# A change to a kernel

A Trainium2 kernel in Tile. Each change is traced through the code before it is run; then its result is given, and at the end why.

## The inputs

From the reference program:

~~~python
kernel_name = 'mk_adj_resnorm_d2_adj_64_15752b'
def setup_inputs(seed: int = 0):
    np.random.seed(seed)
    _w = jnp.asarray
    def _rec_inputs():
        import jax
        import jax.numpy as jnp
        _gk = jax.random.key(seed)
        x = -0.0005207 + 1.001 * jax.random.normal(jax.random.fold_in(_gk, 1), (16, 1024, 64), jnp.float32)
        _w = (1.0 + jnp.arange(1024, dtype=jnp.float32)) ** -0.5
        _w = _w / _w.mean()
        _pij = jnp.clip(0.015625 * _w[:, None] * _w[None, :], 0.0, 1.0)
        _a = jax.random.uniform(jax.random.fold_in(_gk, 2), (1024, 1024)) < _pij
        _a = jnp.logical_or(_a, jnp.swapaxes(_a, -1, -2))
        _a = jnp.logical_or(_a, jnp.eye(1024, dtype=bool))
        _af = _a.astype(jnp.float32)
        _af = _af * jax.random.uniform(jax.random.fold_in(_gk, 3), (1024, 1024), jnp.float32, 0.05, 1)
        adj = _af
        return x, adj
    x, adj = _rec_inputs()
    def _L0_gnn_setup():
        import jax, jax.numpy as jnp
        import numpy as np
        B, N, C_IN, C_OUT = (16, 2048, 64, 64)
        key = jax.random.key(seed)
        ks = jax.random.split(key, 7)
        scale = 1.0 / np.sqrt(C_IN)
        return {'x': jax.random.normal(ks[0], (B, N, C_IN), dtype=jnp.float32), 'adj': jax.random.uniform(ks[1], (N, N), dtype=jnp.float32), 'Wq': jax.random.normal(ks[2], (C_OUT, C_IN), dtype=jnp.float32) * scale, 'bq': jax.random.normal(ks[3], (C_OUT,), dtype=jnp.float32) * scale, 'Wk': jax.random.normal(ks[4], (C_OUT, C_IN), dtype=jnp.float32) * scale, 'bk': jax.random.normal(ks[5], (C_OUT,), dtype=jnp.float32) * scale, 'Wv': jax.random.normal(ks[6], (C_OUT, C_IN), dtype=jnp.float32) * scale}
    _L0_gnn_all = _L0_gnn_setup()
    _L0_gnn_in = {k: v for k, v in _L0_gnn_all.items() if k in ('Wq', 'bq', 'Wk', 'bk', 'Wv', )}
    del _L0_gnn_all
    def _L1_gnn_setup():
        import jax, jax.numpy as jnp
        import numpy as np
        B, N, IN_SIZE, K, OUT = (32, 2048, 64, 2, 64)
        NUM_MATRICES = 2 * K + 1
        key = jax.random.key(seed)
        k1, k2, k3, k4 = jax.random.split(key, 4)
        inputs_and_state = jax.random.normal(k1, (B, N, IN_SIZE), dtype=jnp.float32)
        support0 = jax.random.uniform(k2, (N, N), dtype=jnp.float32) / N
        support1 = jax.random.uniform(k3, (N, N), dtype=jnp.float32) / N
        fan_in, fan_out = (IN_SIZE * NUM_MATRICES, OUT)
        std = 1.414 * np.sqrt(2.0 / (fan_in + fan_out))
        weight = jax.random.normal(k4, (fan_in, fan_out), dtype=jnp.float32) * std
        bias = jnp.zeros((OUT,), dtype=jnp.float32)
        return {'inputs_and_state': inputs_and_state, 'support0': support0, 'support1': support1, 'weight': weight, 'bias': bias}
    _L1_gnn_all = _L1_gnn_setup()
    _L1_gnn_in = {k: v for k, v in _L1_gnn_all.items() if k in ('weight', 'bias', )}
    del _L1_gnn_all
    return {
        "x": x,
        "adj": adj,
        "L0_gnn_Wq": _L0_gnn_in["Wq"],
        "L0_gnn_bq": _L0_gnn_in["bq"],
        "L0_gnn_Wk": _L0_gnn_in["Wk"],
        "L0_gnn_bk": _L0_gnn_in["bk"],
        "L0_gnn_Wv": _L0_gnn_in["Wv"],
        "L1_gnn_weight": _L1_gnn_in["weight"],
        "L1_gnn_bias": _L1_gnn_in["bias"],
    }
~~~

## The kernel

This version passes the check below. Parts that the changes do not touch are left out, as marked.

~~~python
from contextlib import ExitStack
import concourse.bass as bass
import concourse.tile as tile
from concourse import mybir
from concourse.bass import ts
from concourse.masks import make_identity
from concourse._compat import with_exitstack
FP = mybir.dt.float32
AF = mybir.ActivationFunctionType
ALU = mybir.AluOpType
AX = mybir.AxisListType
@with_exitstack
def gnn_kernel(
    ctx: ExitStack,
    tc: tile.TileContext,
    x: bass.AP,
    adjT: bass.AP,
    wqT: bass.AP,
    bq: bass.AP,
    wkT: bass.AP,
    bk: bass.AP,
    wvT: bass.AP,
# ... lines 23 to 25 left out
):
    nc = tc.nc
    N, B, C = out.shape
    P = 128
    K8 = N // P
    NP = B // 2
    HP = NP // 2
    H = 512
    G = 16
    EPS = 1e-5
    WARM = 7
    assert 2 * C == P and N == 2 * H and B * C == 2 * H and 2 * K8 == G and B == G
    const = ctx.enter_context(tc.tile_pool(name="const", bufs=1))
    big = ctx.enter_context(tc.tile_pool(name="big", bufs=1))
    small = ctx.enter_context(tc.tile_pool(name="small", bufs=4))
    att = ctx.enter_context(tc.tile_pool(name="att", bufs=2))
    psum = ExitStack()
    pf, pacc, psc = (
        to.enter_context(tc.tile_pool(name=name, bufs=bufs, space=bass.MemoryType.PSUM))
        for to, name, bufs in ((ctx, "pf", 1), (ctx, "pacc", 1), (psum, "psc", 2))
    )
    dram = ctx.enter_context(tc.tile_pool(name="dram", bufs=2, space=bass.MemoryType.DRAM))
    ctx.enter_context(tc.manual_schedule())
    half = [slice(j * C, (j + 1) * C) for j in range(2)]
    f_last = [1]
    def next_tag():
        f_last[0] = 1 - f_last[0]
        return f"f{f_last[0]}"
    def f_tile(name):
        return pf.tile([P, H], FP, tag=next_tag(), name=name)
    def f_other(name):
        return pf.tile([P, H], FP, tag=f"f{1 - f_last[0]}", name=name)
    def sc_tile(name):
        return psc.tile([P, N], FP, tag="sc", name=name)
    xs = big.tile([P, NP, K8, P], FP, tag="xs", name="xs")
    aT = big.tile([P, K8, N], FP, tag="aT", name="aT")
    g2 = const.tile([P, P], FP, tag="g2", name="g2")
    nc.vector.memset(g2, 0.0)
    early = att.tile([P, N], FP, tag="oT", name="early", bufs=1)
    wqk = early[0:C, 0:128].rearrange("p (s c) -> p s c", s=2)
    w1s = early[:, 256:576].rearrange("p (s c) -> p s c", s=5)
    wv2 = const.tile([P, P], FP, tag="wv2", name="wv2")
    nc.vector.memset(wv2, 0.0)
    bks = const.tile([C, 1], FP, tag="bks", name="bks")
    b1r = const.tile([1, C], FP, tag="b1r", name="b1r")
    a_in = adjT.rearrange("(k p) i -> p k i", p=P)
    x_in = x.rearrange("p q k b c -> p q k (b c)")
    def load_x(pairs, ks):
        nc.sync.dma_start(xs[:, pairs, ks], x_in[:, pairs, ks])
    def load_a(ks, r):
        nc.sync.dma_start(aT[:, ks, ts(r, H)], a_in[:, ks, ts(r, H)])
    first = slice(0, 2)
    load_x(first, slice(0, 1))
    load_a(slice(0, 1), 0)
    for k in range(1, K8):
        if k in (1, 2, 4):
            load_x(first, slice(k, 2 * k))
        load_a(slice(k, k + 1), 0)
        if k == 5:
            nc.sync.dma_start(wqk[:, 0], wqT)
            nc.sync.dma_start(wqk[:, 1], wkT)
    nc.sync.dma_start(bks, bk[:, None])
    nc.sync.dma_start(b1r, b1[None, :])
    load_x(slice(2, 4), slice(0, 8))
    for k in (4, 6, 0, 2):
        load_a(slice(k, k + 2), 1)
    for j in range(2):
        nc.sync.dma_start(wv2[half[j], half[j]], wvT)
        nc.sync.dma_start(w1s[half[j]], w1.rearrange("(s c) o -> c s o", c=C))
    for q in (4, 6):
        load_x(slice(q, q + 2), slice(0, 8))
    idle = f_tile("idle")
    for _ in range(WARM):
        nc.tensor.matmul(idle[:, 0:P], g2, g2, start=True, stop=True)
    ident = const.tile([P, P], FP, tag="ident", name="ident")
    make_identity(nc, ident)
    expo = const.tile([P, G], FP, tag="expo", name="expo")
    nc.vector.memset(expo, -0.5)
    ones = const.tile([1, P], FP, tag="ones", name="ones")
    nc.vector.memset(ones, 1.0)
    def centred(w):
        rows, n, _ = w.shape
        s = small.tile([P, n], FP, tag="cs", name="cs")
        nc.vector.tensor_reduce(s[0:rows], w, AX.X, ALU.add)
        nc.vector.scalar_tensor_tensor(
            w, s[0:rows, :, None].to_broadcast([rows, n, C]), -1.0 / C, w, op0=ALU.mult, op1=ALU.add
        )
    w3 = const.tile([P, 3, C], FP, tag="w3", name="w3")
    w24 = const.tile([P, C], FP, tag="w24", name="w24")
    def value_weights():
        for j in range(2):
            centred(wv2[half[j], None, half[j]])
    def mix_weights():
        nc.vector.tensor_add(w24, w1s[:, 2], w1s[:, 4])
        nc.vector.tensor_scalar(w3[:, 0], w24, 2.0, None, op0=ALU.mult)
        nc.vector.tensor_add(w3[:, 1], w1s[:, 1], w1s[:, 3])
        nc.vector.tensor_sub(w3[:, 2], w1s[:, 0], w24)
        for j in range(2):
            nc.vector.tensor_add(w3[half[j], 2], w3[half[j], 2], ident[half[j], half[j]])
        centred(w3)
    UY = big.tile([P, K8, 2 * H], FP, tag="uy", name="UY")
    XB = big.tile([P, K8, 2 * H], FP, tag="xb", name="XB")
    K4 = K8 // 2
    Q = H // 2
    S = big.tile([P, 3, K4, H], FP, tag="s", name="S")
    def a_block(r, c):
        return aT[:, K4 * c : K4 * (c + 1), H * r : H * (r + 1)]
    SIDE = {
        1: a_block(0, 0), 2: a_block(0, 1), 3: S[:, 2], 4: a_block(1, 1),
        5: S[:, 0], 6: S[:, 1], 7: a_block(1, 0),
    }
    def sums_of_adj(*which):
        for n in which:
            out, x, y, op = {
                3: (SIDE[7], SIDE[1], SIDE[7], ALU.subtract),
                2: (SIDE[6], SIDE[4], SIDE[7], ALU.subtract),
                1: (SIDE[5], SIDE[6], SIDE[1], ALU.add),
                4: (SIDE[3], SIDE[2], SIDE[6], ALU.subtract),
            }[n]
            nc.vector.tensor_tensor(out, x, y, op)
    def quarter(big_tile, h, r, c):
        t = big_tile[:, K4 * r : K4 * (r + 1), h * H + c * Q : h * H + (c + 1) * Q]
        return t.rearrange("p k (q f) -> p q k f", q=2)
    def x_quarter(h, r, c):
        q = HP * h + 2 * c
        return xs[:, q : q + 2, K4 * r : K4 * (r + 1)]
    def into(big_tile, h):
        def d(r, c, group):
            i = K4 * r + group[0]
            t = big_tile[:, i : i + len(group), h * H + c * Q : h * H + (c + 1) * Q]
            return t.rearrange("p g (q f) -> p g q f", q=2)
        return d
    def into_x(h):
        def d(r, c, group):
            q, i = HP * h + 2 * c, K4 * r + group[0]
            return xs[:, q : q + 2, i : i + len(group)].rearrange("p q g f -> p g q f")
        return d
    def place(t):
        return t.rearrange("p (k q f) -> p q k f", k=K4, q=2)
    FIRST = {
        1: "u=", 2: "00=", 4: "10=", 6: "10+p u+p", 7: "10+p 11=", 5: "11+p u+p", 3: "01=",
    }
    SECOND = {
        1: "u=", 2: "00=", 6: "u+p", 7: "10= 11=", 4: "10+p", 5: "11+p u+p", 3: "01=",
    }
    THIRD = {
# ... lines 172 to 174 left out
    class Hop:
        def __init__(self, b, d, t, u, todo):
            self.b, self.d, self.u, self.todo = b, d, u, todo
            self.side = {1: b(0, 0), 2: b(1, 0), 3: b(1, 1), 4: t[3], 5: t[0], 6: t[1], 7: t[2]}
        def sums(self, *which):
            b, s = self.b, self.side
            for n in which:
                out, x, y = {
                    1: (s[5], b(0, 1), b(0, 0)), 2: (s[6], b(1, 1), s[5]),
                    3: (s[7], s[6], b(0, 0)), 4: (s[4], b(1, 0), s[6]),
                }[n]
                nc.vector.tensor_tensor(out, x, y, ALU.subtract)
        def unit(self, po, n, i, k, split, start):
            for t in range(2 if split else 1):
                w = C if split else P
                j = i * P + t * w
                nc.tensor.matmul(
                    po[t * w : (t + 1) * w], SIDE[n][:, k, j : j + w], self.side[n][:, :, k, :],
                    start=start, stop=True, skip_group_check=True,
                )
        def quadrants(self, po, n, i, t, ks):
            made = []
            for k in ks:
                made += [
                    nc.tensor.matmul(
                        po[half[c]], SIDE[n][half[t], k, i * P + c * C : i * P + (c + 1) * C],
                        self.side[n][half[t], :, k, :],
                        start=t == 0 and k == 0, stop=True, skip_group_check=True,
                    )
                    for c in range(2)
                ]
            return made
        def product(self, po, n, group, split, first=True):
            for g, i in enumerate(group):
                for k in range(K4):
                    self.unit(po[:, ts(g, Q)], n, i, k, split, first and g % 2 == 0 and k == 0)
        def evict(self, po, n, group, copy=nc.vector.tensor_copy):
            po = po[:, 0 : len(group) * Q].rearrange("p (g q f) -> p g q f", q=2, f=P)
            u = self.u[:, group[0] : group[-1] + 1].rearrange("p g (q f) -> p g q f", q=2)
            for op in self.todo[n].split():
                if op == "u=":
                    copy(u, po)
                elif op == "u+p":
                    nc.vector.tensor_tensor(u, po, u, ALU.add)
                else:
                    d = self.d(int(op[0]), int(op[1]), group)
                    x, y = {"=": (po, u), "+p": (po, d), "+u": (u, d)}[op[2:]]
                    nc.vector.tensor_tensor(d, x, y, ALU.add)
    A4 = P // 32
    XT, GT, ACC, PU, OT, SQ, RSTD, X0T, XM = ({} for _ in range(9))
    def by_block(t):
        return t.rearrange("c (k a n) -> c a k n", k=K8, a=A4)
    def by_place(t):
        return t.rearrange("c (a k n) -> c a k n", k=K8, a=A4)
    def rows(p):
        return xs[:, p].rearrange("p k (b c) -> p (k b) c", b=2)
    def xT(p):
        if p not in XT:
            XT[p] = att.tile([P, N], FP, tag="xT", name="xT")
        return XT[p]
    def first_xT(b):
        pt = f_tile("pt")
        for k in range(4):
            nc.tensor.transpose(pt[:, ts(k, P)], xs[:, 0, 4 * b + k], ident)
        return lambda: nc.scalar.activation(
            by_place(xT(0))[:, :, 4 * b : 4 * b + 4],
            pt.rearrange("c (k a n) -> c a k n", k=4, a=A4), AF.Copy,
        )
    def transposed(p, dst, queue=nc.gpsimd):
        t = att.tile([P, N], FP, tag="t", name="blocks", bufs=1)
        nc.vector.transpose(
            t.rearrange("p (b k n) -> p k b n", b=A4, k=K8),
            xs[:, p].rearrange("p k (b n) -> p k b n", b=A4),
        )
        d = dram.tile([P, N], FP, tag="d", name="d")
        queue.dma_start(d, t)
        for b in range(A4):
            queue.dma_start(
                dst[32 * b : 32 * b + 32].rearrange("c (a w) -> c a w", a=A4),
                d.rearrange("(a c) (b w) -> b c a w", a=A4, b=A4)[b],
            )
    def project(p, js, pq):
        if 0 in js:
            GT[p] = att.tile([P, N], FP, tag="GT", name="GT")
        for b in range(2):
            for j, t in zip(js, pq):
                nc.tensor.matmul(
                    t[half[b]], g2[half[j], half[j]], xT(p)[half[j], ts(b, H)], start=True, stop=True
                )
        def places():
            for j, t in zip(js, pq):
                for b in range(2):
                    g = by_block(GT[p])[half[j], 2 * b : 2 * b + 2]
                    yield j, g, t[half[b]].rearrange("c (a k n) -> c a k n", a=2, k=K8), gb[half[b]]
        def by_scalar():
            for j, g, q, bias_ in places():
                if j == 0:
                    nc.scalar.activation(g, q, AF.Identity, bias=bias_)
        def by_vector():
            for j, g, q, bias_ in places():
                if j == 1:
                    nc.vector.tensor_scalar(g, q, bias_, None, op0=ALU.add)
        return by_scalar, by_vector
    def means(p):
        XM[p] = small.tile([P, G], FP, tag="xm", name="xm", bufs=NP)
        nc.vector.tensor_reduce(XM[p], rows(p), AX.X, ALU.add)
        nc.vector.tensor_scalar(XM[p], XM[p], 1.0 / C, None, op0=ALU.mult)
    def centre(p):
        nc.vector.tensor_tensor(
            rows(p), rows(p), XM[p][:, :, None].to_broadcast([P, G, C]), ALU.subtract
        )
    def scores(sc, p, m, j, h):
        for c in range(2):
            nc.tensor.matmul(
                sc[half[c], ts(h, H)], GT[p][half[j], m * P + c * C : m * P + (c + 1) * C],
                xT(p)[half[j], ts(h, H)], start=True, stop=True,
            )
    def exps(p, m, j, sc):
        if j == 0:
            PU[p, m] = ([], small.tile([P, 2], FP, tag="es", name="es"))
        es, sm = PU[p, m]
        nm = small.tile([P, 1], FP, tag="nm", name="nm")
        nc.vector.tensor_reduce(nm, sc, AX.X, ALU.max, negate=True)
        e = att.tile([P, N], FP, tag="e", name="e", bufs=4)
        nc.scalar.activation(e, sc, AF.Exp, bias=nm, accum_out=sm[:, j : j + 1])
        es.append(e)
    def scaled(p, m):
        es, sm = PU[p, m]
        ri = small.tile([P, 2], FP, tag="ri", name="ri")
        nc.vector.reciprocal(ri, sm)
        us = small.tile([P, 2, C], FP, tag="us", name="us")
        nc.vector.tensor_tensor(
            us, UY[:, m, ts(p, P)].rearrange("p (j c) -> p j c", j=2),
            ri[:, :, None].to_broadcast([P, 2, C]), ALU.mult,
        )
        PU[p, m] = (es, us)
    def weighted(p, m, t, h):
        if (m, t, h) == (0, 0, 0):
            ACC[p] = pacc.tile([P, N], FP, tag="acc", name="acc")
        es, us = PU[p, m]
        made = [
            nc.tensor.matmul(
                ACC[p][half[j], ts(h, H)], us[half[t], j], es[j][half[t], ts(h, H)],
                start=m == 0 and t == 0, stop=m == K8 - 1, skip_group_check=True,
            )
            for j in range(2)
        ]
        if h == 0 and (t or m):
            behind_mark(made, sum_mark.pop())
        if h == 1 and not (t and m == K8 - 1):
            sum_mark.append(passed(made))
    def attended(p):
        OT[p] = att.tile([P, N], FP, tag="oT", name="oT", bufs=1)
        nc.scalar.activation(by_block(OT[p]), by_place(ACC.pop(p)), AF.Copy)
    def values(p, js, po):
        for k in range(K8):
            for t in range(2):
                for j, o in zip(js, po):
                    n = k * P + t * C
                    nc.tensor.matmul(
                        o[half[t], ts(k, C)], OT[p][half[j], n : n + C], wv2[half[j], half[j]],
                        start=True, stop=True,
                    )
        def by_vector():
            for j, o in zip(js, po):
                r = xs[:, p, :, half[j]]
                nc.vector.tensor_add(r, o.rearrange("p (k c) -> p k c", c=C), r)
        return (lambda: None), by_vector
    def inv_std(sq, n):
        var = small.tile([P, n], FP, tag="var", name="var")
        rows_ = var.rearrange("p (s r) -> p s r", s=sq.shape[1]) if len(sq.shape) == 4 else var
        nc.vector.tensor_reduce(rows_, sq, AX.X, ALU.add)
        nc.vector.tensor_scalar(var, var, EPS, None, op0=ALU.add)
        rstd = small.tile([P, n], FP, tag="rstd", name="rstd", bufs=8)
        nc.gpsimd.tensor_tensor(rstd, var, expo[:, 0:n], ALU.pow)
        return rstd
    def squared(p):
        SQ[p] = att.tile([P, G, C], FP, tag="t", name="sq", bufs=1)
        nc.scalar.activation(SQ[p], rows(p), AF.Square, scale=C**-0.5)
    def spread(p):
        RSTD[p] = inv_std(SQ.pop(p), G)
    def normed(p):
        rstd = RSTD.pop(p)[:, :, None].to_broadcast([P, G, C])
        nc.vector.tensor_tensor(rows(p), rows(p), rstd, ALU.mult)
    def x0T(p):
        X0T[p] = att.tile([P, N], FP, tag="oT", name="x0T", bufs=1)
        transposed(p, X0T[p], nc.sync if p == NP - 1 else nc.gpsimd)
    def x0T_in_order(p):
        t = att.tile([P, N], FP, tag="o", name="x0T_k", bufs=1)
        nc.scalar.activation(by_block(t), by_place(X0T[p]), AF.Copy)
        X0T[p] = t
    def mix(p, kk, js, pm):
        pm = [t.rearrange("p (s k c) -> p s k c", s=4, k=2) for t in pm]
        for k in range(2):
            for c in range(2):
                for j, t in zip(js, pm):
                    n = (kk + k) * P + c * C
                    nc.tensor.matmul(
                        t[half[c], 0:3, k], X0T[p][half[j], n : n + C], w3[half[j]],
                        start=True, stop=True,
                    )
        def part(dst, j):
            return dst[:, kk : kk + 2, p * P + j * C : p * P + (j + 1) * C]
        def by_scalar():
            for j, t in zip(js, pm):
                nc.scalar.activation(part(UY, j), t[:, 0], AF.Copy)
                nc.scalar.activation(part(XB, j), t[:, 1], AF.Copy)
        def by_vector():
            for j, t in zip(js, pm):
                nc.vector.tensor_tensor(
                    xs[:, p, kk : kk + 2, half[j]], t[:, 2],
                    bias[:, None, :].to_broadcast([P, 2, C]), ALU.add,
                )
        return by_scalar, by_vector
    def both(what, *args, banks=None):
        return what(*args, (0, 1), banks or [f_tile(f"both{j}") for j in range(2)])
    u = att.tile([P, K4, Q], FP, tag="u", name="u", bufs=1)
    ONE = [(i,) for i in range(K4)]
    ALL = tuple(range(K4))
    t = [quarter(XB, 0, r, c) for r, c in ((0, 1), (0, 0), (1, 0), (1, 1))]
    hop_0 = Hop(lambda r, c: x_quarter(0, r, c), into(UY, 0), t, u, FIRST)
    t = [quarter(XB, 1, r, c) for r in range(2) for c in range(2)]
    hop_1 = Hop(lambda r, c: x_quarter(1, r, c), into(UY, 1), t, u, SECOND)
    def stream(n, places):
        for k in range(K4):
            for i in range(K4):
                hop_0.unit(places[i], n, i, k, False, k == 0 and i % 2 == 0)
    pu = [sc_tile(f"pu{n}") for n in range(2)]
    stream(1, [pu[0][:, ts(i, Q)] for i in range(K4)])
    hop_0.evict(pu[0], 1, ALL, nc.scalar.copy)
    pw = f_tile("pw")
    for j in range(2):
        nc.tensor.transpose(pw[0:C, ts(j, C)], wqk[:, j], ident[0:C, 0:C])
    wqk_o = early[0:C, 576:704].rearrange("p (s c) -> p s c", s=2)
    nc.vector.tensor_copy(wqk_o, pw[0:C, 0:P].rearrange("p (s c) -> p s c", c=C))
    wqk_d = early[0:C, 704:960].rearrange("p (s c) -> p s c", s=2)
    for j in range(2):
        nc.vector.tensor_copy(wqk_d[:, :, half[j]], wqk_o)
    centred(b1r[:, None, :])
    stream(2, [pu[1][:, ts(i, Q)] for i in range(K4)])
    hop_0.sums(1, 2, 4, 3)
    for b in range(2):
        first_xT(b)()
    pg = f_tile("pg")
    nc.tensor.matmul(pg[:, 0:C], wqk_d[:, 1], wqk_o[:, 0], start=True, stop=True)
    nc.tensor.matmul(pg[:, C : C + 1], wqk_d[:, 0], bks, start=True, stop=True)
    nc.tensor.matmul(pg[:, P : P + C], ones, b1r, start=True, stop=True)
    for j in range(2):
        nc.vector.tensor_copy(g2[half[j], half[j]], pg[half[j], 0:C])
    gb = const.tile([P, 1], FP, tag="gb", name="gb")
    nc.vector.tensor_copy(gb, pg[:, C : C + 1])
    bias = const.tile([P, C], FP, tag="bias", name="bias")
    nc.vector.tensor_copy(bias, pg[:, P : P + C])
    hop_0.evict(pu[1], 2, ALL)
    sums_of_adj(3)
    pv = pacc.tile([P, N], FP, tag="acc", name="pv")
    hop_0.product(pv, 4, (0, 1), False)
    for do in both(project, 0):
        do()
    sums_of_adj(2)
    hop_0.product(pv[:, H:], 4, (2, 3), False)
    hop_0.evict(pv, 4, ALL)
    sc = [sc_tile(f"sc{j}") for j in range(2)]
    for h in range(2):
        for j in range(2):
            scores(sc[j], 0, 0, j, h)
    for j in range(2):
        exps(0, 0, j, sc[j])
    y = [[quarter(UY, 0, r, c) for c in range(2)] for r in range(2)]
    hop_z = Hop(lambda r, c: y[r][c], into(XB, 0), (y[0][1], y[1][1], y[0][0], y[1][0]), u, THIRD)
    runs = []
    for hop, orders in (
        (hop_0, (((6, 7), ONE), ((5, 3), ONE))),
        (hop_1, (((1, 2), ONE), ((6, 7, 4), ONE), ((5, 3), ONE))),
        (hop_z, (((1, 2), ONE), ((3,), ONE), ((5,), ONE), ((6, 7, 4), ONE))),
    ):
        runs += [(hop, n, g) for order, groups in orders for g in groups for n in order]
    two_runs = {(0, 1), (0, 2), (1, 0), (HP, 5), (HP + 1, 5), (HP + 1, 6)}
    first_gap, second_gap = {}, {}
    def at(gap, step, do, *args):
        gap.setdefault(step, []).append(lambda: do(*args))
    at(second_gap, (0, 0), lambda: transposed(1, xT(1)))
    at(first_gap, (0, 1), sums_of_adj, 1)
    at(first_gap, (0, 2), sums_of_adj, 4)
    at(second_gap, (0, 3), value_weights)
    at(second_gap, (0, 5), mix_weights)
    for step, n in ((1, 0), 1), ((1, 1), 2), ((1, 6), 4), ((2, 1), 3):
        at(second_gap, step, hop_1.sums, n)
    for step, n in ((HP + 1, 1), 1), ((HP + 2, 0), 2), ((HP + 2, 1), 3), ((HP + 2, 5), 4):
        at(second_gap, step, hop_z.sums, n)
    for p in range(NP):
        at(second_gap, (p, 5 if p != HP + 2 else 6), means, p)
        if p in (HP + 1, NP - 1):
            at(second_gap, (p, 6), centre, p)
        else:
            at(first_gap, (p + 1, 0), centre, p)
        if p + 1 < NP:
            at(second_gap, (p + 1, 2), spread, p)
            at(second_gap, (p + 1, 3), normed, p)
            at(first_gap, (p + 1, 4), x0T, p)
        if p + 2 < NP:
            at(second_gap, (p, 7), lambda p: transposed(p, xT(p)), p + 2)
    small_of = {(p, 1): (values, p - 1) for p in range(1, NP)}
    small_of.update({(p, 4): (project, p + 1) for p in range(NP - 1)})
    for p in range(NP - 2):
        for i, step in enumerate(((p + 1, 7), (p + 2, 0), (p + 2, 2), (p + 2, 3))):
            small_of[step] = (mix, p, 2 * i)
    SYNC = mybir.DependencyInfo(mybir.DependencyClass.Sync, mybir.DependencyReason.DATA)
    sum_mark = []
    def passed(made):
        mark = nc.sync.nop(nofuse=True)
        for i in made:
            tc.add_manual_dep(mark.ins, i.ins.name, SYNC)
        return mark
    def behind_mark(made, mark):
        for i in made:
            tc.add_manual_dep(i.ins, mark.ins.name, SYNC)
    class Run:
        def __init__(self):
            self.hop, self.n, self.group = runs.pop(0)
            self.po = f_tile(f"p{self.n}")
        def part(self, t, i):
            made = self.hop.quadrants(self.po[:, 0:Q], self.n, self.group[0], t, (2 * i, 2 * i + 1))
            if t == 0 and i == 1:
                self.mark = passed(made[-2:])
            if t == 1 and i == 0:
                behind_mark(made[:2], self.mark)
        def evict(self):
            self.hop.evict(self.po[:, 0:Q], self.n, self.group)
    def whole_run():
        hop, n, group = runs.pop(0)
        po = f_tile(f"p{n}")
        hop.product(po, n, group, True)
        return lambda: hop.evict(po, n, group)
    late = [whole_run() for _ in range(2)]
    tail, before = None, None
    for p in range(NP):
        q = p - 1
        for m in range(K8):
            if (p, m) == (NP - 1, K8 - 1):
                break
            nxt = (p, m + 1) if m + 1 < K8 else (p + 1, 0)
            sc = sc_tile("sc0")
            scores(sc, *nxt, 0, 0)
            if tail:
                tail.part(1, 1)
                tail.evict()
            scores(sc, *nxt, 0, 1)
            if before:
                weighted(*before, 1, 0)
            scaled(p, m)
            for evict in late:
                evict()
            late = []
            if m == 2 and p:
                squared(q)
            todo = [Run() for _ in range(2 if (p, m) in two_runs else 1)]
            if before:
                weighted(*before, 1, 1)
                if m == 0:
                    attended(q)
                PU.pop(before)
            todo[0].part(0, 0)
            what = small_of.get((p, m))
            sc1 = sc_tile("sc1")
            scores(sc1, *nxt, 1, 0)
            if what:
                by_scalar, by_vector = what[0](*what[1:], (0,), [f_other("small0")])
                by_scalar()
            else:
                todo[0].part(0, 1)
            exps(*nxt, 0, sc)
            if m == 6 and p:
                x0T_in_order(q)
            if what:
                by_vector()
            for do in first_gap.get((p, m), ()):
                do()
            scores(sc1, *nxt, 1, 1)
            if what:
                todo[0].part(0, 1)
            elif len(todo) > 1:
                todo[1].part(0, 0)
                todo[1].part(0, 1)
                todo[0].part(1, 0)
            weighted(p, m, 0, 0)
            if what:
                by_scalar, by_vector = what[0](*what[1:], (1,), [f_other("small1")])
                by_scalar()
            exps(*nxt, 1, sc1)
            if what:
                by_vector()
            if len(todo) > 1:
                todo[0].part(1, 1)
                todo[0].evict()
            weighted(p, m, 0, 1)
            todo[-1].part(1, 0)
            for do in second_gap.get((p, m), ()):
                do()
            tail, before = todo[-1], (p, m)
    tail.part(1, 1)
    tail.evict()
    scaled(NP - 1, K8 - 1)
    for h in range(2):
        weighted(*before, 1, h)
    evict = whole_run()
    es, us = PU.pop((NP - 1, K8 - 1))
    for h in range(2):
        for j in range(2):
            made = nc.tensor.matmul(
                ACC[NP - 1][half[j], ts(h, H)], us[:, j], es[j][:, ts(h, H)],
                start=False, stop=True, skip_group_check=True,
            )
            if sum_mark:
                behind_mark([made], sum_mark.pop())
    attended(NP - 1)
    evict()
    assert not runs
    STEPS = (1, 2, 7, 5, 6, 4, 3)
    CHAIN = {6: 1, 3: 5, 4: 7}
    TO = {1: ("00",), 2: ("00",), 5: ("11",), 6: ("01", "10", "11"), 7: ("11",), 3: ("01",), 4: ("10",)}
    FRESH = {(1, "00"), (7, "11"), (6, "01"), (6, "10")}
    q = NP - 1
    for_pool, for_vector = [], []
    def behind(pool=2, vector=1):
        for _ in range(min(vector, len(for_vector))):
            for_vector.pop(0)()
        for _ in range(min(pool, len(for_pool))):
            for_pool.pop(0)()
    def product(po, a, b, start):
        for g in range(2):
            for k in range(a.shape[1]):
                nc.tensor.matmul(
                    po[:, ts(g, b.shape[1] * P)], a[:, k, ts(g, P)], b[:, :, k, :],
                    start=start and g == 0 and k == 0, stop=True, skip_group_check=True,
                )
    def step(po, n, a, b, d, fresh=False, to=TO):
        product(po, a, b, n not in CHAIN)
        n_q = b.shape[1]
        src = po[:, 0 : 2 * n_q * P].rearrange("p (g q f) -> p g q f", q=n_q, f=P)
        for to in to[n]:
            dst = d(int(to[0]), int(to[1]))
            if fresh and (n, to) in FRESH:
                nc.scalar.copy(dst, src)
            else:
                nc.vector.tensor_tensor(dst, src, dst, ALU.add)
    y1 = [[quarter(UY, 1, r, c) for c in range(2)] for r in range(2)]
    t = [quarter(UY, 0, r, c) for r in range(2) for c in range(2)]
    hop_z = Hop(lambda r, c: y1[r][c], None, t, None, None)
    d_z = into(XB, 1)
    held = {}
    TO_Z = {**TO, 5: ("11", "01"), 7: ("11", "10")}
    def z_step(n, g, **kw):
        step(
            held[CHAIN.get(n, n), g], n, SIDE[n][:, :, ts(g, 2 * P)], hop_z.side[n],
            lambda r, c: d_z(r, c, (2 * g, 2 * g + 1)), to=TO_Z,
        )
        behind(**kw)
    def z_block(r, c):
        return XB[:, K4 * r : K4 * (r + 1), ts(c, H)]
    T_F = [UY[:, K4 * r : K4 * (r + 1), ts(c, H)] for r in range(2) for c in range(2)]
    B_F = {
# ... lines 637 to 639 left out
    def sum_of_z(n, k):
        x, y = {
            1: (z_block(0, 1), z_block(0, 0)), 2: (z_block(1, 1), T_F[0]),
            3: (T_F[1], z_block(0, 0)), 4: (z_block(1, 0), T_F[1]),
        }[n]
        x, y, o = (t[:, 2 * k : 2 * k + 2] for t in (x, y, T_F[n - 1]))
        nc.vector.tensor_tensor(o, x, y, ALU.subtract)
    def tiles(*tags):
        return [
            att.tile([P, N], FP, tag=tag, name=f"in_{tag}", bufs={"e": 4, "xT": 2, "GT": 2}.get(tag, 1))
            for tag in tags
        ]
    def blocks_of(t, n):
        return [
            t_[:, ts(j, 2 * n)].rearrange("p (k f) -> p k f", k=2)
            for t_ in t for j in range(N // (2 * n))
        ]
    class Inner:
# ... lines 658 to 671 left out
        @staticmethod
        def sums(which, engine=nc.gpsimd):
            return [lambda x=x: engine.tensor_tensor(*x) for x in which]
        def step(self, n, four_banks, d, fresh=False):
            i = {1: 0, 2: 1, 7: 2, 5: 3}[CHAIN.get(n, n)]
            b = self.b[n].rearrange("p k (q f) -> p q k f", f=P)
            step(four_banks[i], n, self.a[n], b, d, fresh)
    def of_full(n, tags):
        t = tiles(*tags)
        return Inner(
            n, lambda r, c: B_F[n][:, 2 * r : 2 * r + 2, ts(c, Q)],
            blocks_of(t[:2], Q), blocks_of(t[2:], Q),
        )
    def of_z(n, sa, tb):
        return Inner(n, lambda r, c: hop_z.side[n][:, c, 2 * r : 2 * r + 2], sa, tb)
    def in_z(r, c):
        def d(r_, c_):
            k, f = K4 * r + 2 * r_, H + Q * c + P * c_
            return XB[:, k : k + 2, f : f + P].rearrange("p g (q f) -> p g q f", q=1)
        return d
    def own(c):
        t = [att.tile([P, 2, K4, P], FP, tag="e", name=f"own{c}", bufs=4) for c in range(2)]
        return t, lambda r, c: t[c][:, :, 2 * r : 2 * r + 2].rearrange("p q g f -> p g q f")
    def in_x(r, c):
        def d(r_, c_):
            p, k = HP * c + 2 * c_, K4 * r + 2 * r_
            return xs[:, p : p + 2, k : k + 2].rearrange("p q g f -> p g q f")
        return d
    def added(t, r, c):
        def do(j):
            p = HP * c + 2 * j
            nc.gpsimd.dma_start(xs[:, p : p + 2, K4 * r : K4 * (r + 1)], t[j], accum_op=ALU.add)
        return [lambda j=j: do(j) for j in range(2)]
    count = [0]
    class Norm:
        def __init__(self, k, nk, p, n, fast=True):
            self.k, self.nk, self.p, self.n, self.fast = k, nk, p, n, fast
        def square(self):
            i = count[0] % K4
            count[0] += self.nk
            sq = a_block(0, 1)[:, i : i + self.nk, 0 : self.n * P]
            nc.scalar.activation(
                sq.rearrange("p s (q f) -> p q s f", f=P),
                xs[:, self.p : self.p + self.n, self.k : self.k + self.nk], AF.Square, scale=C**-0.5,
            )
            self.sq = sq.rearrange("p s (r c) -> p s r c", c=C)
        def variance(self):
            self.rstd = inv_std(self.sq, self.nk * 2 * self.n)
# ... lines 720 to 737 left out
    W = SIDE[1].rearrange("p k (q f) -> p k q f", f=P)
    def d_w(r, c):
        return W[:, 2 * r : 2 * r + 2, 2 * c : 2 * c + 2]
    def add_w(c, i):
        x_ = xs[:, HP * c : HP * (c + 1), K4 + i : K4 + i + 2]
        w_ = W[:, i : i + 2].rearrange("p k q f -> p q k f")
        nc.vector.tensor_tensor(x_, w_, x_, ALU.add)
    psum.close()
    pw = ctx.enter_context(tc.tile_pool(name="pw", bufs=4, space=bass.MemoryType.PSUM))
    w = [pw.tile([P, H], FP, tag="w", name=f"w{i}") for i in range(4)]
    wide = pacc.tile([P, N], FP, tag="acc", name="wide")
# ... lines 749 to 752 left out
    X, Y = ("xT", "xT", "GT", "GT"), ("o", "t", "oT", "u")
# ... lines 754 to 756 left out
    for evict in both(mix, q - 1, 0) + both(mix, q - 1, 2, banks=w[1:3]):
        evict()
    z_step(2, 0, vector=2)
    for evict in both(values, q, banks=w[1:3]):
# ... lines 761 to 763 left out
    for evict in both(mix, q - 1, K8 - 4):
# ... lines 765 to 767 left out
    for evict in both(mix, q - 1, K8 - 2):
# ... lines 769 to 771 left out
    for do in for_vector:
# ... lines 773 to 780 left out
    for kk, banks in (0, None), (2, (w[1], w[0])):
        for evict in both(mix, q, kk, banks=banks):
# ... lines 783 to 792 left out
    for do in added(U, 0, 0) + z3.sums(z3.of_a) + z4.sums(z4.of_a):
        do()
    z_step(1, 1)
    for evict in both(mix, q, K8 - 4):
        evict()
    z_step(5, 0)
    for evict in both(mix, q, K8 - 2):
# ... lines 800 to 804 left out
    for do in (
        z3.sums(z3.of_b) + z4.sums(z4.of_b) + two.sums(two.of_a) + two.sums(two.of_b)
    ):
# ... lines 808 to 812 left out
    def next_banks(n):
        b = turn[:n]
        turn[:] = turn[n:] + b
        return b
# ... lines 817 to 859 left out
    def wide_step(n, r, c, i, cols):
        po = next_banks(1)[0][:, 0 : cols.stop - cols.start]
        for k in range(K4):
            nc.tensor.matmul(
                po, SIDE[n][:, k, ts(i, P)], B_F[n][:, k, cols], start=k == 0, stop=k == K4 - 1
            )
        p = HP * c + cols.start // P
        x_ = xs[:, p : p + (cols.stop - cols.start) // P, K4 * r + i]
        nc.vector.tensor_tensor(x_, po.rearrange("p (q f) -> p q f", f=P), x_, ALU.add)
        return K4 * r + i, p, (cols.stop - cols.start) // P
# ... lines 870 to 874 left out
    for do in added(U, 1, 0):
# ... lines 876 to 905 left out
_OUTS = [((1024, 16, 64), "float32")]
def kernel(**inputs):
# ... lines 908 to 926 left out
    arrays, args = {}, []
    for name, v in laid.items():
        v = _np.ascontiguousarray(v)
        arrays[f"in_{name}_dram"] = v
        args.append(nc.dram_tensor(f"in_{name}_dram", v.shape, _mybir.dt.from_np(v.dtype), kind="ExternalInput").ap())
    for i, (shape, dtype) in enumerate(_OUTS):
        dt = _mybir.dt.from_np(_np.dtype(dtype))
        args.append(nc.dram_tensor(f"out_{i}_dram", shape, dt, kind="ExternalOutput").ap())
# ... lines 935 to 940 left out
~~~

## The check

Each version is built for the chip and then run in the instruction-level simulator with its race detector on. The run must end, and the outputs must be finite and agree with the reference within bounds. A version can fail by a data race, a semaphore race, a deadlock, NaN or inf, wrong values, a read of memory that it has not written, or a refusal by the build. The simulator fills memory that was never written with NaN and refuses most reads of bytes that still belong to an earlier tile. Tile gives a tile its slot at its first write; tiles of one tag take their slots in the order in which the code first writes them, while other ready work may be reordered; a deadlock over slots is found when the kernel is built.

## Change 1, to the kernel above

~~~diff
--- before.py
+++ after.py
@@ -122,7 +122,6 @@
         nc.vector.tensor_sub(w3[:, 2], w1s[:, 0], w24)
         for j in range(2):
             nc.vector.tensor_add(w3[half[j], 2], w3[half[j], 2], ident[half[j], half[j]])
-        centred(w3)
     UY = big.tile([P, K8, 2 * H], FP, tag="uy", name="UY")
     XB = big.tile([P, K8, 2 * H], FP, tag="xb", name="XB")
     K4 = K8 // 2
@@ -256,32 +255,34 @@
     def project(p, js, pq):
         if 0 in js:
             GT[p] = att.tile([P, N], FP, tag="GT", name="GT")
-        for b in range(2):
-            for j, t in zip(js, pq):
-                nc.tensor.matmul(
-                    t[half[b]], g2[half[j], half[j]], xT(p)[half[j], ts(b, H)], start=True, stop=True
-                )
-        def places():
+        def made():
+            for b in range(2):
+                for j, t in zip(js, pq):
+                    nc.tensor.matmul(
+                        t[half[b]], g2[half[j], half[j]], xT(p)[half[j], ts(b, H)],
+                        start=True, stop=True,
+                    )
+        def places(vector):
             for j, t in zip(js, pq):
                 for b in range(2):
-                    g = by_block(GT[p])[half[j], 2 * b : 2 * b + 2]
-                    yield j, g, t[half[b]].rearrange("c (a k n) -> c a k n", a=2, k=K8), gb[half[b]]
+                    if vector == ((j, b) == (0, 1) if len(js) == 1 else j == 1):
+                        g = by_block(GT[p])[half[j], 2 * b : 2 * b + 2]
+                        q = t[half[b]].rearrange("c (a k n) -> c a k n", a=2, k=K8)
+                        yield g, q, gb[half[b]]
         def by_scalar():
-            for j, g, q, bias_ in places():
-                if j == 0:
-                    nc.scalar.activation(g, q, AF.Identity, bias=bias_)
+            for g, q, bias_ in places(False):
+                nc.scalar.activation(g, q, AF.Identity, bias=bias_)
         def by_vector():
-            for j, g, q, bias_ in places():
-                if j == 1:
-                    nc.vector.tensor_scalar(g, q, bias_, None, op0=ALU.add)
-        return by_scalar, by_vector
+            for g, q, bias_ in places(True):
+                nc.vector.tensor_scalar(g, q, bias_, None, op0=ALU.add)
+        return (made,), by_scalar, by_vector
     def means(p):
         XM[p] = small.tile([P, G], FP, tag="xm", name="xm", bufs=NP)
         nc.vector.tensor_reduce(XM[p], rows(p), AX.X, ALU.add)
-        nc.vector.tensor_scalar(XM[p], XM[p], 1.0 / C, None, op0=ALU.mult)
     def centre(p):
-        nc.vector.tensor_tensor(
-            rows(p), rows(p), XM[p][:, :, None].to_broadcast([P, G, C]), ALU.subtract
+        nc.vector.scalar_tensor_tensor(
+            rows(p), XM[p][:, :, None].to_broadcast([P, G, C]), -1.0 / C, rows(p),
+            op0=ALU.mult, op1=ALU.add,
         )
     def scores(sc, p, m, j, h):
         for c in range(2):
@@ -323,23 +324,27 @@
             behind_mark(made, sum_mark.pop())
         if h == 1 and not (t and m == K8 - 1):
             sum_mark.append(passed(made))
-    def attended(p):
-        OT[p] = att.tile([P, N], FP, tag="oT", name="oT", bufs=1)
-        nc.scalar.activation(by_block(OT[p]), by_place(ACC.pop(p)), AF.Copy)
+    def attended(p, h):
+        if h == 0:
+            OT[p] = att.tile([P, N], FP, tag="oT", name="oT", bufs=1)
+        a = slice(2 * h, 2 * h + 2)
+        nc.scalar.activation(by_block(OT[p])[:, a], by_place(ACC[p])[:, a], AF.Copy)
     def values(p, js, po):
-        for k in range(K8):
-            for t in range(2):
-                for j, o in zip(js, po):
-                    n = k * P + t * C
-                    nc.tensor.matmul(
-                        o[half[t], ts(k, C)], OT[p][half[j], n : n + C], wv2[half[j], half[j]],
-                        start=True, stop=True,
-                    )
+        def made(ks):
+            for k in ks:
+                for t in range(2):
+                    for j, o in zip(js, po):
+                        n = k * P + t * C
+                        nc.tensor.matmul(
+                            o[half[t], ts(k, C)], OT[p][half[j], n : n + C], wv2[half[j], half[j]],
+                            start=True, stop=True,
+                        )
         def by_vector():
             for j, o in zip(js, po):
                 r = xs[:, p, :, half[j]]
                 nc.vector.tensor_add(r, o.rearrange("p (k c) -> p k c", c=C), r)
-        return (lambda: None), by_vector
+        parts = [lambda b=b: made(range(4 * b, 4 * b + 4)) for b in range(2)]
+        return parts, (lambda: None), by_vector
     def inv_std(sq, n):
         var = small.tile([P, n], FP, tag="var", name="var")
         rows_ = var.rearrange("p (s r) -> p s r", s=sq.shape[1]) if len(sq.shape) == 4 else var
@@ -365,14 +370,15 @@
         X0T[p] = t
     def mix(p, kk, js, pm):
         pm = [t.rearrange("p (s k c) -> p s k c", s=4, k=2) for t in pm]
-        for k in range(2):
-            for c in range(2):
-                for j, t in zip(js, pm):
-                    n = (kk + k) * P + c * C
-                    nc.tensor.matmul(
-                        t[half[c], 0:3, k], X0T[p][half[j], n : n + C], w3[half[j]],
-                        start=True, stop=True,
-                    )
+        def made():
+            for k in range(2):
+                for c in range(2):
+                    for j, t in zip(js, pm):
+                        n = (kk + k) * P + c * C
+                        nc.tensor.matmul(
+                            t[half[c], 0:3, k], X0T[p][half[j], n : n + C], w3[half[j]],
+                            start=True, stop=True,
+                        )
         def part(dst, j):
             return dst[:, kk : kk + 2, p * P + j * C : p * P + (j + 1) * C]
         def by_scalar():
@@ -385,9 +391,12 @@
                     xs[:, p, kk : kk + 2, half[j]], t[:, 2],
                     bias[:, None, :].to_broadcast([P, 2, C]), ALU.add,
                 )
-        return by_scalar, by_vector
+        return (made,), by_scalar, by_vector
     def both(what, *args, banks=None):
-        return what(*args, (0, 1), banks or [f_tile(f"both{j}") for j in range(2)])
+        parts, *evict = what(*args, (0, 1), banks or [f_tile(f"both{j}") for j in range(2)])
+        for do in parts:
+            do()
+        return tuple(evict)
     u = att.tile([P, K4, Q], FP, tag="u", name="u", bufs=1)
     ONE = [(i,) for i in range(K4)]
     ALL = tuple(range(K4))
@@ -445,8 +454,8 @@
     runs = []
     for hop, orders in (
         (hop_0, (((6, 7), ONE), ((5, 3), ONE))),
-        (hop_1, (((1, 2), ONE), ((6, 7, 4), ONE), ((5, 3), ONE))),
-        (hop_z, (((1, 2), ONE), ((3,), ONE), ((5,), ONE), ((6, 7, 4), ONE))),
+        (hop_1, (((1, 2), ONE), ((6,), ONE), ((7,), ONE), ((4,), ONE), ((5, 3), ONE))),
+        (hop_z, (((1, 2), ONE), ((3,), ONE), ((5,), ONE), ((6,), ONE), ((7,), ONE), ((4,), ONE))),
     ):
         runs += [(hop, n, g) for order, groups in orders for g in groups for n in order]
     two_runs = {(0, 1), (0, 2), (1, 0), (HP, 5), (HP + 1, 5), (HP + 1, 6)}
@@ -456,24 +465,22 @@
     at(second_gap, (0, 0), lambda: transposed(1, xT(1)))
     at(first_gap, (0, 1), sums_of_adj, 1)
     at(first_gap, (0, 2), sums_of_adj, 4)
-    at(second_gap, (0, 3), value_weights)
-    at(second_gap, (0, 5), mix_weights)
-    for step, n in ((1, 0), 1), ((1, 1), 2), ((1, 6), 4), ((2, 1), 3):
-        at(second_gap, step, hop_1.sums, n)
-    for step, n in ((HP + 1, 1), 1), ((HP + 2, 0), 2), ((HP + 2, 1), 3), ((HP + 2, 5), 4):
-        at(second_gap, step, hop_z.sums, n)
+    at(first_gap, (0, 3), mix_weights)
+    at(first_gap, (0, 4), value_weights)
+    for step, n in ((1, 0), 1), ((2, 0), 2), ((2, 5), 3), ((3, 0), 4):
+        at(first_gap, step, hop_1.sums, n)
+    at(first_gap, (1, 0), centred, w3)
+    for step, n in ((HP + 1, 5), 1), ((HP + 2, 0), 2), ((HP + 2, 7), 3), ((NP - 1, 0), 4):
+        at(first_gap, step, hop_z.sums, n)
     for p in range(NP):
-        at(second_gap, (p, 5 if p != HP + 2 else 6), means, p)
-        if p in (HP + 1, NP - 1):
-            at(second_gap, (p, 6), centre, p)
-        else:
-            at(first_gap, (p + 1, 0), centre, p)
+        at(first_gap, {2: (2, 1), 6: (4, 5)}.get(p, (p, 5)), means, p)
+        at(first_gap, {6: (5, 6)}.get(p, (p, 6)), centre, p)
         if p + 1 < NP:
-            at(second_gap, (p + 1, 2), spread, p)
-            at(second_gap, (p + 1, 3), normed, p)
+            at(first_gap, (p + 1, 2), spread, p)
+            at(first_gap, (p + 1, 3), normed, p)
             at(first_gap, (p + 1, 4), x0T, p)
         if p + 2 < NP:
-            at(second_gap, (p, 7), lambda p: transposed(p, xT(p)), p + 2)
+            at(first_gap, (p, 7), lambda p: transposed(p, xT(p)), p + 2)
     small_of = {(p, 1): (values, p - 1) for p in range(1, NP)}
     small_of.update({(p, 4): (project, p + 1) for p in range(NP - 1)})
     for p in range(NP - 2):
@@ -522,6 +529,8 @@
             scores(sc, *nxt, 0, 1)
             if before:
                 weighted(*before, 1, 0)
+                if m == 0:
+                    attended(q, 0)
             scaled(p, m)
             for evict in late:
                 evict()
@@ -532,14 +541,18 @@
             if before:
                 weighted(*before, 1, 1)
                 if m == 0:
-                    attended(q)
+                    attended(q, 1)
                 PU.pop(before)
             todo[0].part(0, 0)
             what = small_of.get((p, m))
             sc1 = sc_tile("sc1")
+            if what:
+                parts, by_scalar, by_vector = what[0](*what[1:], (0,), [f_other("small0")])
+                parts[0]()
             scores(sc1, *nxt, 1, 0)
             if what:
-                by_scalar, by_vector = what[0](*what[1:], (0,), [f_other("small0")])
+                for do in parts[1:]:
+                    do()
                 by_scalar()
             else:
                 todo[0].part(0, 1)
@@ -559,15 +572,19 @@
                 todo[0].part(1, 0)
             weighted(p, m, 0, 0)
             if what:
-                by_scalar, by_vector = what[0](*what[1:], (1,), [f_other("small1")])
+                parts, by_scalar, by_vector = what[0](*what[1:], (1,), [f_other("small1")])
+                parts[0]()
                 by_scalar()
-            exps(*nxt, 1, sc1)
-            if what:
-                by_vector()
             if len(todo) > 1:
                 todo[0].part(1, 1)
                 todo[0].evict()
             weighted(p, m, 0, 1)
+            if what:
+                for do in parts[1:]:
+                    do()
+            exps(*nxt, 1, sc1)
+            if what:
+                by_vector()
             todo[-1].part(1, 0)
             for do in second_gap.get((p, m), ()):
                 do()
@@ -587,7 +604,8 @@
             )
             if sum_mark:
                 behind_mark([made], sum_mark.pop())
-    attended(NP - 1)
+    for h in range(2):
+        attended(NP - 1, h)
     evict()
     assert not runs
     STEPS = (1, 2, 7, 5, 6, 4, 3)
~~~

### Trace

1. The hunks in order.
 - `mix_weights` loses `centred(w3)`.
 - `project`, `values` and `mix` return `parts, by_scalar, by_vector`, so their matmuls run later. `project` splits its evictions differently over ScalarE and VectorE (tiles f0/f1, GT).
 - `means`/`centre` move the factor 1/C into `scalar_tensor_tensor` (xs, XM).
 - `attended(p, h)` copies half of `acc` (2 banks) into tag oT; `ACC.pop` becomes `ACC[p]`.
 - `both` runs the parts.
 - `runs` regroups 6, 7, 4 for `hop_1` and `hop_z`.
 - Many gap entries move (XB, UY, xs, w3, wv2, tag t, xT).
 - In the main loop, parts run around `scores` and `weighted`, and `exps(*nxt, 1, sc1)` comes later.
 - The final `attended` becomes two calls.

2. Does `project` still evict every piece? The test is `vector == ((j, b) == (0, 1) if len(js) == 1 else j == 1)`.
 - js=(0,): b=0 goes to ScalarE, b=1 to VectorE.
 - js=(1,): both go to ScalarE, and `by_vector` is empty.
 - js=(0,1): j=0 goes to ScalarE, j=1 to VectorE.
 Each piece is written once. Bias `gb[half[b]]` matches input `t[half[b]]`. In the js=(0,) case ScalarE reads PSUM partitions 0-63 and VectorE 64-127 of one bank; the Trainium skill's PSUM page says different quadrants do not collide.

3. Can an eviction run ahead of its matmuls? For small1, `parts[0](); by_scalar()` comes first and `parts[1:]` follows `weighted(p, m, 0, 1)`. `project` and `mix` return `(made,)`, so nothing remains after `parts[0]`. Only `values` has two parts, and its scalar function is `lambda: None`; its `by_vector` comes after both parts. For small0, `parts[1:]` precedes `by_scalar`. `values` parts cover k 0-3 and 4-7, hence all 512 columns.

4. f tags. The step's run takes tag A, small0 and small1 take tag B. The earlier holder of B is the tail run, whose `tail.part(1, 1)` and `tail.evict()` open the step. small0's `by_vector` precedes small1's first matmul. small1's `by_vector` precedes the next step's `Run`. `two_runs`, with HP=4, is (0,1),(0,2),(1,0),(4,5),(5,5),(5,6). `small_of` has m=1 from p=1, m=4, m=7 from p=1, and m=0,2,3 from p=2, so no step holds both kinds.

5. The halves of `attended`. `by_place` has a outermost, each a covering 256 columns; a=0..1 is columns 0-511, one bank, complete after `weighted(*before, 1, 0)` with before=(q,7). The second call follows `weighted(*before, 1, 1)`, which fills columns 512-1023. TensorE may write bank 1 while ScalarE reads bank 0. `OT[q]` is read first by `values` at (p,1), after both halves. The next acc tile is first written by `weighted(p, 0, 0, 0)`, later in the code. For oT: `OT` at (p,0), read at (p,1), then `x0T` at (p,4), read at (p,6), and `OT` again at (p+1,0). No holder has a reader behind its successor.

6. `sum_mark` and row tiles. Two row tiles of one tiling mode that write one bank and quadrant need ordering. The sequence of `weighted` calls is unchanged: pop at h=0 when t or m, push at h=1 except t=1, m=7. `Run.part` keeps its mark. Each small tile holds one j, hence one row tile per bank, and small1's j=1 follows release of small0's bank.

7. Run count. `hop_0` has 16 runs: 2 late, 10 over p=0, 2 at (1,0), then (1,1) and (1,2). `hop_1` has 28:
 - (1,3)-(2,2): n=1,2.
 - (2,3)-(2,6): n=6. (2,7)-(3,2): n=7. (3,3)-(3,6): n=4.
 - (3,7)-(4,5): n=5,3, with two runs in (4,5).
 `hop_z` has 28:
 - (4,6) on through the first run of (5,5): n=1,2.
 - the rest of (5,5) to (5,7): n=3. (6,0)-(6,3): n=5. (6,4)-(6,7): n=6. (7,0)-(7,3): n=7.
 - (7,4)-(7,6) and the closing `whole_run`: n=4.
 The total meets `assert not runs`. In SECOND, per i, `u+p` (6) still precedes `10= 11=` (7), then `10+p` (4); `u` is indexed by group, so the i's do not disturb each other. THIRD is left out, but the per-i order of its ops stays as it was.

8. `hop_1.sums`: 1 at (1,0), 2 at (2,0) for n=6 at (2,3), 3 at (2,5) for n=7 at (2,7), 4 at (3,0) for n=4 at (3,3). Each is ahead of its reader, and all read raw xs of pairs 4-7, centred first at (4,6).

9. `hop_z.sums` work in place in UY, so early placement could destroy inputs.
 - Sum 1 at (5,5) changes y01, read by n=5 from (6,0); pair 3's mix ends at (5,3).
 - Sum 2 at (6,0) overwrites y11, which n=3 reads raw. The last n=3 run starts at (5,7), and its `tail.part(1, 1)` opens (6,0), ahead of `first_gap`.
 - Sum 3 at (6,7) overwrites y00, with n=1 finished at (5,4) and its tail at (5,5); n=7 reads from (7,0).
 - Sum 4 at (7,0) overwrites y10, with n=2's last run begun at (5,5); n=4 reads from (7,4).
 All hold.

10. Does `centre` touch xs while a hop or a transpose still wants the raw x? Pair 0 is centred at (0,6). The remaining `hop_0` runs 5 and 3 read XB scratch and pairs 2,3; pair 2 changes at (2,6), after the end at (1,2). Pair 4 changes at (4,6); n=3 of `hop_1` reads pairs 6,7, its last tail opening (4,6). Pair 6 changes at (5,6), while `transposed(6, ...)` is at (4,7). Means of 2 and 6, at (2,1) and (4,5), precede their centring. The result is x + sum·(-1/C), equal to the old one; no printed reader of XM expects a mean.

11. Weights and slots. w1s in `early` is read at (0,3), before OT takes oT at (1,0). w3 is centred at (1,0), before its first `mix` at (1,7); wv2 at (0,4), before (1,1). `squared(q)` precedes `spread` within m=2, then tag t passes to `x0T` at m=4 and to `transposed` at m=7. xT(p+2) at (p,7) replaces xT(p), last read at (p,6). Tag e holds two tiles for the current step and two for the next, four in all, since `weighted(*before, 1, 1)`, the last read of the earlier two, comes first.

12. `scalar_tensor_tensor` has operands [128,16,64], all from partition 0, in the form `centred` uses. `both` returns a two-item tuple, so `both(...) + both(...)` still concatenates. Uses of changed helpers in left-out tail lines cannot be checked.

13. Nothing fails on the printed lines. The riskiest new access is sum 2 of `hop_z` over y11 at (6,0); `tail.part(1, 1)` ahead of `first_gap` closes it, with Tile ordering the write behind that read. The forecast is a pass.

Verdict before the run: it passes the check (chance of passing: 88 in 100).

### Result

The version passed the check. It also gave the right result on a Trainium2 chip.

## Why change 1 passed

A near version read memory that it had not written, or went out of bounds:

~~~text
RuntimeError: Attempt to read data for sbuf tensor XB_136 (id: 19) accessed memory that's uninitialized
~~~

From that version to this one:

~~~diff
--- before.py
+++ after.py
@@ -455,6 +455,6 @@
     for hop, orders in (
         (hop_0, (((6, 7), ONE), ((5, 3), ONE))),
-        (hop_1, (((1, 2), ONE), ((6, 7, 4), ONE), ((5, 3), ONE))),
-        (hop_z, (((1, 2), ONE), ((3,), ONE), ((5,), ONE), ((6, 7, 4), ONE))),
+        (hop_1, (((1, 2), ONE), ((6,), ONE), ((7,), ONE), ((4,), ONE), ((5, 3), ONE))),
+        (hop_z, (((1, 2), ONE), ((3,), ONE), ((5,), ONE), ((6,), ONE), ((7,), ONE), ((4,), ONE))),
     ):
         runs += [(hop, n, g) for order, groups in orders for g in groups for n in order]
~~~

What most easily breaks is reading a `hop_1` scratch side before its sum exists. The change delays sums 2 to 4 (sum 1 only moves to the first gap of its step), so the four stand at `((1, 0), 1), ((2, 0), 2), ((2, 5), 3), ((3, 0), 4)`. Sides 4 to 7 are quarters of the second half of `XB`, and only `hop_1.sums` has written them by then. By count, `hop_1` starts n=6 at (2,3).

The near version kept `((6, 7, 4), ONE)`. Its second run there, n=7, comes at (2,4), one step before sum 3 writes side 7, and the first n=4 run comes at (2,5), before sum 4 at (3,0). That matches the message about uninitialized `XB_136`. The message does not name the instruction, so n=7 is the likely reader.

With `((6,), ONE), ((7,), ONE), ((4,), ONE)` the four n=6 runs fill (2,3) to (2,6), n=7 begins at (2,7) and n=4 at (3,3), each after its sum. Per index the order 6, 7, 4 stays, so `u+p`, `10= 11=` and `10+p` still follow one another.

For `hop_z` the old order would have read y00 at (6,5) before sum 3 at (6,7): written but unsummed data, hence likely wrong values (not run).

The deciding rule, that a sum be written in the code before its product reads it, comes from the code; the refusal comes from the message.

The trace in hindsight. The forecast was right. Steps 7 and 8 decided it: the recount of runs gives n=7 at (2,7) against sum 3 at (2,5), and n=4 at (3,3) against sum 4 at (3,0), as the trace has them. Step 13 ranked sum 2 of `hop_z` as riskiest, while the near version broke on `XB` scratch, which step 8 had closed. Step 7 rested partly on `THIRD`, whose lines are left out, and step 12 left the omitted tail callers of the changed helpers open; the pass settles both for this version.

To carry over. When scheduled sums are moved later and products are regrouped in one change, count the step of each product's first run and check that the sum filling its operand stands at an earlier point in the code.
